# A change to a kernel

A Trainium2 kernel in raw Bass. Each change is traced through the code before it is run; then its result is given, and at the end why.

## The inputs

From the reference program:

~~~python
kernel_name = 'mk_decoder_postln_d1_seqx_r4_445c36'
~~~

The reference program's inputs, by name, type and shape:

~~~text
x: float32 [4, 512, 512]
ctx_1024: float32 [4, 512, 256]
L0_attn_log_decay: float32 [16]
L0_attn_Wq: float32 [512, 512]
L0_attn_Wk: float32 [512, 512]
L0_attn_Wv: float32 [512, 512]
L0_attn_Wo: float32 [512, 512]
L0_attn_Wg1: float32 [512, 32]
L0_attn_Wg2: float32 [32, 512]
L0_attn_norm_w: float32 [512]
L0_xattn_Wq: float32 [128, 256]
L0_xattn_bq: float32 [128]
L0_xattn_Wk: float32 [128, 256]
L0_xattn_bk: float32 [128]
L0_ffn_gate_w: float32 [512, 1536]
L0_ffn_up_w: float32 [512, 1536]
L0_ffn_down_w: float32 [1536, 512]
L0_ffn_gate_scale: float32 [1536]
L0_ffn_up_scale: float32 [1536]
L0_ffn_down_scale: float32 [512]
~~~

## The kernel

This version passes the check below. Parts that the changes do not touch are left out, as marked.

~~~python
from contextlib import ExitStack
import concourse.bass as bass
from concourse import mybir
F32 = mybir.dt.float32
F32R = mybir.dt.float32r
F16 = mybir.dt.float16
BF16 = mybir.dt.bfloat16
U32 = mybir.dt.uint32
I32 = mybir.dt.int32
ALU = mybir.AluOpType
ACT = mybir.ActivationFunctionType
AX_X = mybir.AxisListType.X
P = 128
B, N, D = 4, 512, 512
H, HD = 16, 32
C = N // P
K = D // P
G = K
# ... lines 19 to 27 left out
PA_USES = C + C + 2 * G
B5_USES = 1 + 3 * G
# ... lines 30 to 33 left out
def build(nc, x, ctx_in, ld, wq, wk, wv, wo, wg1, wg2, nw, xwq, xbq, xwk, xbk,
# ... lines 35 to 42 left out
    with ExitStack() as top:
# ... lines 44 to 56 left out
        with ExitStack() as ph:
# ... lines 58 to 60 left out
            for w in ("wq", "wk", "wv"):
# ... lines 62 to 81 left out
            state = s1("state", [P, C - 1, HD])
            state_d = s1("state_d", [P, HD])
            state_bd = s1("state_bd", [P, C - 1, J, HD])
            decay = s1("decay", [P, G, J, P])
            qdec = s1("qdec", [P, G, P])
            kdec = s1("kdec", [P, G, P])
            cdec = s1("cdec", [P, G, HD])
# ... lines 89 to 108 left out
            ldp = s1("ldp", [P, G])
            ldn = s1("ldn", [P, G])
            ld127 = s1("ld127", [P, G])
            nw_p = s1("nw_p", [P, K])
            wq_raw = wdn[:, 4:12, :].rearrange("p f d -> p (f d)").bitcast(F32).rearrange("p (k d) -> p k d", k=K)
            wk_raw = v[:]
# ... lines 115 to 122 left out
            wq_loaded, wk_loaded, wv_loaded, wo_loaded = (
                sem("wq_loaded"), sem("wk_loaded"), sem("wv_loaded"), sem("wo_loaded"))
# ... lines 125 to 129 left out
            wqk_hi_done, wqk_lo_done, wvo_hi_done, wg_hi_done, wlo_done = (
                sem("wqk_hi_done"), sem("wqk_lo_done"), sem("wvo_hi_done"), sem("wg_hi_done"), sem("wlo_done"))
# ... lines 132 to 134 left out
            y_loaded = [sem(f"y{i}_loaded") for i in range(2)]
            x1_stored = [sem(f"x1_{i}_stored") for i in range(2)]
            raw_loaded = [sem(f"raw{i}_loaded") for i in range(2)]
            magic_exp, magic_ready, raw_added, prep_done = (
                sem("magic_exp"), sem("magic_ready"), sem("raw_added"), sem("prep_done"))
            pa_ps, pa_done, xth_done, tanh_done = sem("pa_ps"), sem("pa_done"), sem("xth_done"), sem("tanh_done")
            b5_ps, b5_done, g1h_done = sem("b5_ps"), sem("b5_done"), sem("g1h_done")
            qhi_done, q_split, khi_done, k_split = sem("qhi_done"), sem("q_split"), sem("khi_done"), sem("k_split")
            kd_ready, qd_ready = sem("kd_ready"), sem("qd_ready")
            sc_ps, probs_done, pv_done, og_done = sem("sc_ps"), sem("probs_done"), sem("pv_done"), sem("og_done")
            state_step, state_ready = sem("state_step"), sem("state_ready")
            sq_ready, ss_ready = sem("sq_ready"), sem("ss_ready")
            ss_scaled, rs_ready, ogn_ready = sem("ss_scaled"), sem("rs_ready"), sem("ogn_ready")
            ot_ps, oth_done, ot_done, wo_ps, y_done = (
                sem("ot_ps"), sem("oth_done"), sem("ot_done"), sem("wo_ps"), sem("y_done"))
# ... lines 150 to 157 stand in the diff
                return PA_USES * b + n + 1
            def pa_read(b, n):
                return 2 + PA_USES * b + n + 1
            G1, KN, ST, GA = 0, 1, 2, 3
            def b5_result(b, n):
                return B5_USES * b + n + 1
            def b5_free(b, n):
                return B5_USES * b + n + 1
            def b5_read(b, n):
                return 1 + B5_USES * b + n + 1
            def heads(b, nb):
# ... lines 169 to 198 stand in the diff
                return st
# ... lines 200 to 209 stand in the diff
                    ("X", "at", 2, 3), ("X", "squares"), ("X", "x1t", 0, 1), ("turned", b, 0), ("X", "x1t", 2, 3), ("out", b, 0),
                    ("turned", b, 1), ("X", "xm", 0), ("out", b, 1), ("turned", b, 2), ("X", "xm", 1), ("out", b, 2),
# ... lines 212 to 218 stand in the diff
                with eng.Fori(0, B - 1) as i:
                    for st in heads(i, i + 1) + outputs_and_values(i, i + 1):
                        stage(*st)
                for st in last_batch():
                    if st[0] == "X":
                        x_stage(0, st[1:])
                    else:
                        stage(*st)
                pipeline(eng, x_stage, inner_tile, down_tile)
            def run_loads(sp, stage, first_loads, loop):
# ... lines 229 to 235 stand in the diff
                with sp.Fori(0, B - 1) as i:
                    for st in heads(i, i + 1) + outputs_and_values(i, i + 1):
                        stage(*st)
                for st in last_batch():
                    if st[0] == "X":
                        x_stage(0, st[1:])
                    else:
                        stage(*st)
                loop()
        with ExitStack() as ph:
            def s2(name, shape, dt=F32):
                return sb(name, shape, dt, ph)
            xw_raw = s2("xw_raw", [P, 2, CTX])
            cn = s2("cn", [P, C, CTX])
            xw_hi = s2("xw_hi", [P, 2, KC, P], F32R)
# ... lines 251 to 329 left out
            def sync_phase2(sp):
                def first_loads():
                    sp.wait_ge(pa_ps, PA_USES * (B + 1))
                    sp.dma_start(xw_raw[:, 0, :], xwq).then_inc(xw_loaded, 16)
                    sp.dma_start(xw_raw[:, 1, :], xwk).then_inc(xw_loaded, 16)
                    sp.dma_start(cn[:], ctx_t[0]).then_inc(cn_loaded, 16)
                    for s in x1_stored:
                        sp.wait_ge(s, 16 + 32)
                    for t in range(C):
                        sp.dma_start(x1n[:, t, :], x1_dram[t]).then_inc(x1_loaded[t], 16)
                    sp.dma_start(xb[:, 0:1], xbq.rearrange("(p a) -> p a", a=1)).then_inc(xb_loaded, 16)
                    sp.dma_start(xb[:, 1:2], xbk.rearrange("(p a) -> p a", a=1)).then_inc(xb_loaded, 16)
                    sp.dma_start(gs[:], gate_s.rearrange("(f p) -> p f", p=P), allow_slow_non_contiguous=True).then_inc(sc_loaded, 16)
                    sp.dma_start(us[:], up_s.rearrange("(f p) -> p f", p=P), allow_slow_non_contiguous=True).then_inc(sc_loaded, 16)
                def store(i, t):
                    sp.wait_ge(out_ready, i * C + t + 1)
                    sp.dma_start(out_t[i * C + t], y3[:, t, :]).then_inc(out_stored[t], 16)
                def loop():
                    sp.wait_ge(x1_ready, B * C)
                    sp.dma_start(down_b[:], down_s.rearrange("(a n) -> a n", a=1).to_broadcast([P, D])
                                 ).then_inc(down_loaded, 16)
                    for s in x1_stored:
                        sp.wait_ge(s, 16 + 16 * B * C // 2)
                    with sp.Fori(0, B - 1) as i:
                        sp.wait_ge(xp_ps, xp_result(i, CT + KC - 1))
                        sp.dma_start(cn[:], ctx_t[i + 1]).then_inc(cn_loaded, 16)
                        for t in range(C):
                            sp.wait_ge(xp_done, xp_read(i, XM + t))
                            sp.dma_start(x1n[:, t, :], x1_dram[(i + 1) * C + t]).then_inc(x1_loaded[t], 16)
# ... lines 359 to 362 left out
                    for t in range(C):
                        sp.wait_ge(out_stored[t], 16 * (B + 1))
                return first_loads, loop
            def gpsimd_phase2(pool):
# ... lines 367 to 373 left out
                def x_stage(b, st):
                    if st[0] == "weights":
                        pool.sem_inc(flo_done, 2)
# ... lines 377 to 380 left out
                    elif st[0] == "squares":
                        pool.wait_ge(og_done, 1 + B * G)
# ... lines 383 to 405 left out
            def scalar_phase2(act):
# ... lines 407 to 411 left out
                def x_stage(b, st):
# ... lines 413 to 418 left out
                    elif st[0] == "squares":
                        act.wait_ge(og_done, 1 + B * G)
# ... lines 421 to 466 left out
            def tensor_phase2(pe):
                def column_norms():
                    pe.wait_ge(const2, 3)
                    pe.wait_ge(og_done, 1 + B * G)
# ... lines 471 to 483 left out
                def three(out_, a_hi, a_lo, b_hi, b_lo, ks):
                    for k in ks:
                        for q, (a, bb) in enumerate(((a_hi, b_hi), (a_hi, b_lo), (a_lo, b_hi))):
# ... lines 487 to 495 left out
                def x_stage(b, st):
                    if st[0] == "weights":
                        pe.wait_ge(xw_loaded, 32)
                        pe.wait_ge(pa_done, 2 + PA_USES * B)
# ... lines 500 to 546 left out
                def inner_tile(i, f):
# ... lines 548 to 550 left out
                    for w, (first_bank, ready) in enumerate(((0, g_ps), (2, u_ps))):
                        for k in range(K):
                            for q, xt in enumerate((x2t_hi, x2t_lo)):
# ... lines 554 to 556 left out
                def down_tile(i, t):
# ... lines 558 to 561 left out
                    for f in range(FT):
                        for q, fa in enumerate((fu_hi, fu_lo)):
# ... lines 564 to 567 left out
            def vector_phase2(dve):
# ... lines 569 to 583 left out
                def finish_scales():
# ... lines 585 to 589 left out
                    dve.sem_inc(back_done, 1)
# ... lines 591 to 613 left out
                def x_stage(b, st):
                    if st[0] == "weights":
                        dve.sem_inc(xp_done, 2)
                        dve.sem_inc(gu_done, 2)
                        dve.sem_inc(dn_done, 2)
                        for t in range(C):
                            dve.sem_inc(out_stored[t], 16)
# ... lines 621 to 635 left out
                    elif st[0] == "squares":
                        dve.wait_ge(og_done, 1 + B * G)
# ... lines 638 to 713 left out
                    if t >= 1:
                        stats3(i, t - 1)
                    if t >= 2:
                        norm3(i, t - 2)
                    if t == C - 1:
                        stats3(i, t)
                        norm3(i, t - 1)
                        norm3(i, t)
                return x_stage, inner_tile, down_tile
        with nc.Block() as block:
            @block.sync
            def _(sp):
                sp.dma_start(ldb[:], ld.rearrange("(a h) -> a h", a=1).to_broadcast([P, H])
                             ).then_inc(ld_loaded, 16)
                for j in range(J):
# ... lines 729 to 735 stand in the diff
                    n = b * PREP + r
                    if r < 6:
                        src = (gate_t, up_t)[r // 3][b, :, (r % 3) * 512:(r % 3 + 1) * 512]
                    else:
                        src = down_t[b * 3 + (r - 6)]
                    sp.wait_ge(prep_done, n + 1 if r == 0 else n)
                    sp.dma_start(raw[:, r % 2, :], src).then_inc(raw_loaded[r % 2], 16)
                def load_y(b, c):
                    sp.wait_ge(x1_stored[c % 2], 32 * b + 16 * (c // 2) + 16)
                    sp.dma_start(y[:, c % 2, :], x_t[b * C + c]).then_inc(y_loaded[c % 2], 16)
                def store_x1(b, c):
                    sp.wait_ge(x1_ready, b * C + c + 1)
                    sp.dma_start(x1_dram[b * C + c], y[:, c % 2, :]).then_inc(x1_stored[c % 2], 16)
                def stage(name, b, *a):
                    if name == "x":
                        t = a[0]
                        if isinstance(b, int) and t < 2:
                            load_x(b, t)
                        if t >= 2:
                            sp.wait_ge(pa_ps, pa_result(b, t - 2))
                            load_x(b, t)
                        if isinstance(b, int) and t == 3:
# ... lines 758 to 764 stand in the diff
                        elif a[0] == PREP - 1 and not isinstance(b, int):
                            load_raw(b + 1, 0)
                            load_raw(b + 1, 1)
                    elif name == "scores" and a == (0, 1):
                        if not isinstance(b, int):
                            for t in range(2):
                                sp.wait_ge(pa_ps, pa_result(b, t + 2))
                                load_x(b + 1, t)
                    elif name == "scores" and a == (G - 1, 0):
                        sp.wait_ge(wlo_done, K + 3)
                        load_y(b, 0)
                        load_y(b, 1)
                    elif name == "out" and a[0] >= 1:
                        store_x1(b, a[0] - 1)
                        if a[0] + 1 < C:
                            load_y(b, a[0] + 1)
                    elif name == "end":
                        store_x1(b, C - 1)
                run_loads(sp, stage, *sync_phase2(sp))
            @block.gpsimd
            def _(pool):
                nc.gpsimd.memset(ident[:], 0.0).then_inc(ident_zero, 1)
                nc.gpsimd.iota(diff_i, pattern=[[1, P]], base=0, channel_multiplier=-1).then_inc(iota_done, 1)
                nc.gpsimd.iota(ramp_i, pattern=[[1, P]], base=0, channel_multiplier=0).then_inc(iota_done, 1)
                pool.wait_ge(ident_zero, 1)
                nc.gpsimd.affine_select(out=ident[:], in_=ident[:], compare_op=ALU.not_equal, fill=1.0,
                                        base=0, pattern=[[-1, P]], channel_multiplier=1).then_inc(const_done, 1)
                pool.sem_inc(prep_done, 1)
                nc.gpsimd.memset(neg_half[:], -0.5)
                nc.gpsimd.memset(eps_tile[:], EPS)
                nc.gpsimd.memset(eps_group[:], EPS * GROUP_SCALE)
                nc.gpsimd.memset(blocks_of_4[:], 1.0).then_inc(blocks_step, 1)
                pool.wait_ge(blocks_step, 1)
                nc.gpsimd.affine_select(out=blocks_of_4[:], in_=blocks_of_4[:], compare_op=ALU.is_ge, fill=0.0,
                                        base=0, pattern=[[-HD, J], [0, HD]], channel_multiplier=1
                                        ).then_inc(blocks_step, 1)
                pool.wait_ge(blocks_step, 2)
                nc.gpsimd.affine_select(out=blocks_of_4[:], in_=blocks_of_4[:], compare_op=ALU.is_ge, fill=0.0,
                                        base=HD - 1, pattern=[[HD, J], [0, HD]], channel_multiplier=-1
                                        ).then_inc(blocks_step, 1)
                for h in range(H):
                    pool.wait_ge(masks_exp, h + 1)
                    dh = decay[:, h // J, h % J, :]
                    nc.gpsimd.affine_select(out=dh, in_=dh, compare_op=ALU.is_ge,
                                            fill=0.0, base=0, pattern=[[1, P]], channel_multiplier=-1
                                            ).then_inc(masks_done, 1)
# ... lines 811 to 823 left out
                    pool.wait_ge(wvo_hi_done, K + k + 1)
                    nc.gpsimd.tensor_tensor(w_lo["wo"][:, k, :], wo_raw[:, k, :], f32v(w_hi["wo"][:, k, :]),
                                            ALU.subtract).then_inc(wlo_done, 1)
                pool.wait_ge(tables_done, 1)
                def stage(name, b, *a):
                    if name == "prep":
                        r = a[0]
                        pool.wait_ge(magic_ready, b * PREP + r + 1)
                        piece = raw[:, r % 2, :]
                        nc.gpsimd.tensor_tensor(piece, piece, magic[:], ALU.add).then_inc(raw_added, 1)
                        pool.wait_ge(raw_added, b * PREP + r + 1)
                        if r < 6:
                            dst = wgu[:, r // 3, b, (r % 3) * 512:(r % 3 + 1) * 512]
                        else:
                            dst = wdn[:, b * 3 + (r - 6), :]
# ... lines 839 to 849 stand in the diff
                        else:
                            pool.wait_ge(pa_done, pa_read(b, V0 + C - 1))
                        nc.gpsimd.tensor_tensor(
                            qd[:], qf[:, P:N].rearrange("p (c s) -> p c s", c=C - 1),
                            qdec[:, g, :].unsqueeze(1).to_broadcast([P, C - 1, P]), ALU.mult).then_inc(qd_ready, 1)
                    elif name == "norm":
                        g = a[0]
                        n = b * G + g + 1
                        pool.wait_ge(ss_ready, n)
                        nc.gpsimd.tensor_tensor(ss_e[:], ss[:], eps_group[:], ALU.add).then_inc(ss_scaled, 1)
                        pool.wait_ge(ss_scaled, n)
                        nc.gpsimd.tensor_tensor(rs[:], ss_e[:], neg_half[:], ALU.pow).then_inc(rs_ready, 1)
                        pool.wait_ge(rs_ready, n)
                        o4 = og[:, :, g * P:(g + 1) * P].rearrange("p c (j e) -> p c j e", j=J)
                        rs4 = rs[:].rearrange("p (c j) -> p c j", c=C).unsqueeze(3).to_broadcast([P, C, J, HD])
                        nc.gpsimd.tensor_tensor(o4, o4, rs4, ALU.mult).then_inc(ogn_ready, 1)
                    elif name == "out":
                        n = b * C + a[0] + 1
                        pool.wait_ge(mv_ready, n)
                        nc.gpsimd.tensor_tensor(var_e[:], mv[:, 1:2], eps_tile[:], ALU.add
                                                ).then_inc(var_ready, 1)
                        pool.wait_ge(var_ready, n)
                        nc.gpsimd.tensor_tensor(rstd[:], var_e[:], neg_half[:, 0:1], ALU.pow
                                                ).then_inc(rstd_ready, 1)
                run(pool, stage, *gpsimd_phase2(pool))
            @block.scalar
            def _(act):
                act.dma_start(wv_raw, wv.rearrange("(k p) n -> p k n", p=P)).then_inc(wv_loaded, 16)
                act.dma_start(nw_p[:], nw.rearrange("(k p) -> p k", p=P), allow_slow_non_contiguous=True
# ... lines 879 to 890 left out
                for g in range(G):
                    nc.scalar.activation(qdec[:, g, :], ramp, ACT.Exp, scale=ldp[:, g:g + 1],
                                         bias=ldp[:, g:g + 1])
                    mm = nc.scalar.activation(kdec[:, g, :], ramp, ACT.Exp, scale=ldn[:, g:g + 1],
                                              bias=ld127[:, g:g + 1])
                mm.then_inc(tables_done, 1)
                for w, w_raw, loaded, count in (("wv", wv_raw, wv_loaded, 16), ("wo", wo_raw, wo_scaled, K)):
                    act.wait_ge(loaded, count)
                    for k in range(K):
                        nc.scalar.activation(w_hi[w][:, k, :], w_raw[:, k, :], ACT.Copy).then_inc(wvo_hi_done, 1)
                def stage(name, b, *a):
                    if name == "x":
                        t = a[0]
                        act.wait_ge(pa_ps, pa_result(b, t))
                        nc.scalar.activation(xt_hi[:, :, t * P:(t + 1) * P],
# ... lines 906 to 912 stand in the diff
                        if name == "q" and (a[0] > 0 or not isinstance(b, int)):
                            act.wait_ge(q_split, m - 1)
                            act.wait_ge(qd_ready, m - 1)
                        if name == "k" and (a[0] > 0 or not isinstance(b, int)):
                            act.wait_ge(k_split, m - 1)
                            act.wait_ge(kd_ready, m - 1)
                        nc.scalar.activation(dst, bank[n % 2][:], ACT.Tanh, scale=0.5).then_inc(tanh_done, 1)
                        if name == "q":
                            act.wait_ge(pa_done, pa_read(b, n))
                            if a[0] == 0 and isinstance(b, int):
                                act.wait_ge(qb_zero, 2)
                            for j in range(J):
                                r = slice(j * HD, (j + 1) * HD)
                                mm = nc.scalar.activation(qb_hi[r, :, j % 2, :],
                                                          qf[r, :].rearrange("p (c s) -> p c s", c=C), ACT.Copy)
                                mm.then_inc(qhi_done, 1)
                        elif name == "k":
                            act.wait_ge(pa_done, pa_read(b, n))
# ... lines 931 to 934 left out
                    elif name == "gated":
                        n = b * G + a[0] + 1
# ... lines 937 to 939 left out
                    elif name == "k_turned":
# ... lines 941 to 944 left out
                    elif name == "gate":
                        n = 3 * a[0] + GA
                        act.wait_ge(b5_ps, b5_result(b, n))
                        act.wait_ge(og_done, b * G + a[0] + 1)
# ... lines 949 to 956 left out
            def _(pe):
                pe.sem_inc(pa_ps, PA_USES)
                def values_wait(b, g, c):
                    if c == 0:
                        pe.wait_ge(og_done, b * G + g + 1)
                    pe.wait_ge(probs_done, 2 + b * 16 + g * 4 + 2 * (c // 2) + 2)
                    if c == 1:
                        pe.wait_ge(qd_ready, b * G + g + 1)
                        pe.wait_ge(state_ready, b * G + g + 1)
# ... lines 966 to 971 left out
                                          v[:, c, cols], start=(c + j == 0), stop=(c == C - 1 and j == J - 1),
                                          skip_group_check=True)
                    if j == J - 1:
                        mm.then_inc(pv_done, 1)
                def stage(name, b, *a):
                    first_batch = isinstance(b, int) and b == 0
                    if name == "x":
                        t = a[0]
                        if first_batch and t == 0:
                            pe.wait_ge(const_done, 1)
                        pe.wait_ge(xin_loaded[t % 2], 32 * b + 16 * (t // 2 + 1))
                        pe.wait_ge(pa_done, pa_free(b, t))
                        for k in range(K):
                            mm = nc.tensor.transpose(bank[t % 2][:, k * P:(k + 1) * P],
                                                     xin[:, t % 2, k * P:(k + 1) * P], ident[:])
# ... lines 987 to 997 stand in the diff
                            values_wait(*between)
                        for k in range(K):
                            for i, (wt, xt) in enumerate(((w_hi, xt_hi), (w_hi, xt_lo), (w_lo, xt_hi))):
                                mm = nc.tensor.matmul(bank[n % 2][:], wt["w" + name][:, k, g * P:(g + 1) * P],
                                                      xt[:, k, :], start=(k + i == 0), stop=(k == K - 1 and i == 2))
                            if k == K - 1:
                                mm.then_inc(pa_ps, 1)
                            if between:
                                value(*between, k)
                    elif name == "v":
                        t = a[0]
                        n = V0 + t
                        if first_batch and t == 0:
                            pe.wait_ge(wlo_done, K)
                        pe.wait_ge(pa_done, pa_free(b, n))
                        for k in range(K):
                            for i, (xt, wt) in enumerate(((xt_hi, w_hi), (xt_hi, w_lo), (xt_lo, w_hi))):
# ... lines 1015 to 1017 left out
                    elif name == "g1":
# ... lines 1019 to 1021 left out
                        for k in range(K):
                            for i, (wt, xt) in enumerate(((wg1_hi, xt_hi), (wg1_hi, xt_lo), (wg1_lo, xt_hi))):
# ... lines 1024 to 1026 left out
                    elif name == "scores":
                        g, w = a
                        if w == 0:
                            pe.wait_ge(q_split, b * G + g + 1)
                            pe.wait_ge(k_split, b * G + g + 1)
                        pe.wait_ge(probs_done, b * 16 + g * 4 + w * 2 + 2)
                        for c2 in range(2):
                            ch = slice((2 * w + c2) * P, (2 * w + c2 + 1) * P)
                            for i, (kt, qb) in enumerate(((kt_hi, qb_hi), (kt_hi, qb_lo), (kt_lo, qb_hi))):
                                for p in range(2):
                                    r = slice(p * 2 * HD, (p + 1) * 2 * HD)
                                    mm = nc.tensor.matmul(bank[2 + p][:, c2 * 2 * P:(c2 + 1) * 2 * P], kt[r, ch],
                                                          qb[r, 2 * w + c2, :, :], start=(i == 0), stop=(i == 2))
                                    if c2 == 1 and i == 2:
                                        mm.then_inc(sc_ps, 1)
                    elif name == "values":
                        g, c = a
                        values_wait(b, g, c)
                        for j in range(J):
                            value(b, g, c, j)
                    elif name == "k_turned":
                        g = a[0]
                        pe.wait_ge(kd_ready, b * G + g + 1)
                        pe.wait_ge(b5_done, b5_free(b, 3 * g + KN))
                        for c in range(C - 1):
                            mm = nc.tensor.transpose(bank[5][:, c * P:(c + 1) * P], kd[:, c, :], ident[:])
# ... lines 1053 to 1058 stand in the diff
                                cols = slice((g * J + j) * HD, (g * J + j + 1) * HD)
                                mm = nc.tensor.matmul(bank[5][j * HD:(j + 1) * HD, c * HD:(c + 1) * HD],
                                                      kn[:, c, j * HD:(j + 1) * HD], v[:, c, cols],
                                                      start=True, stop=True)
                        mm.then_inc(b5_ps, 1)
                    elif name == "gate":
                        g = a[0]
                        pe.wait_ge(b5_done, b5_free(b, 3 * g + GA))
                        for c in range(C):
                            mm = nc.tensor.matmul(bank[5][:, c * P:(c + 1) * P], g1_st[:, c * P:(c + 1) * P],
                                                  wg2_st[:, g * P:(g + 1) * P], start=True, stop=True)
                        mm.then_inc(b5_ps, 1)
                    elif name == "turned":
                        c = a[0]
                        pe.wait_ge(ogn_ready, b * G + G)
                        pe.wait_ge(ot_done, b * C + c + 1)
# ... lines 1075 to 1078 left out
                    elif name == "out":
# ... lines 1080 to 1084 left out
                        for k in range(K):
                            for i, (ot, wt) in enumerate(((ot_hi, w_hi), (ot_hi, w_lo), (ot_lo, w_hi))):
# ... lines 1087 to 1089 left out
                run(pe, stage, *tensor_phase2(pe))
            @block.vector
            def _(dve):
                dve.sem_inc(pa_done, 2)
                dve.sem_inc(b5_done, 1)
                dve.sem_inc(probs_done, 2)
                dve.sem_inc(og_done, 1)
                dve.sem_inc(ot_done, 1)
                dve.sem_inc(y_done, 1)
                dve.sem_inc(x1_stored[0], 16)
                dve.sem_inc(x1_stored[1], 16)
                dve.wait_ge(iota_done, 2)
                nc.vector.tensor_scalar(diff, diff_i, 0.0, None, ALU.max).then_inc(ramps_done, 1)
                nc.vector.tensor_copy(ramp, ramp_i).then_inc(ramps_done, 1)
                for qb in (qb_hi, qb_lo):
                    nc.vector.memset(f32v(qb[:]), 0.0).then_inc(qb_zero, 1)
# ... lines 1106 to 1112 stand in the diff
                    for k in range(K):
                        dve.wait_ge(wqk_hi_done, i * K + k + 1)
                        nc.vector.tensor_tensor(w_lo[w][:, k, :], w_raw[:, k, :], f32v(w_hi[w][:, k, :]),
                                                ALU.subtract).then_inc(wqk_lo_done, 1)
                dve.wait_ge(g1raw_loaded, 64)
                nc.vector.tensor_copy(wg1_hi[:], g1raw).then_inc(wg_hi_done, 1)
                dve.wait_ge(g2raw_loaded, 64)
                nc.vector.tensor_copy(wg2_st[:], g2raw).then_inc(wg_hi_done, 1)
                dve.wait_ge(small_loaded, 16)
                dve.wait_ge(wo_loaded, 16)
                for k in range(K):
                    nc.vector.tensor_scalar(wo_raw[:, k, :], wo_raw[:, k, :], nw_p[:, k:k + 1],
                                            GROUP_SCALE ** 0.5 / 16, ALU.mult, ALU.mult).then_inc(wo_scaled, 1)
                dve.wait_ge(tables_done, 1)
                nc.vector.tensor_copy(cdec[:], qdec[:, :, P - 1:P].to_broadcast([P, G, HD])).then_inc(tables_done, 1)
                def x1(b, c):
                    dve.wait_ge(rstd_ready, b * C + c + 1)
                    nc.vector.tensor_scalar(y[:, c % 2, :], y[:, c % 2, :], mv[:, 0:1], rstd[:],
                                            ALU.subtract, ALU.mult).then_inc(x1_ready, 1)
                def stage(name, b, *a):
                    if name == "prep":
                        r = a[0]
                        n = b * PREP + r + 1
                        dve.wait_ge(prep_done, n)
                        dve.wait_ge(raw_loaded[r % 2], 16 * (b * (PREP // 2 + (r + 1) % 2) + r // 2 + 1))
                        nc.vector.tensor_scalar(magic[:].bitcast(U32), raw[:, r % 2, :].bitcast(U32), 0x7F800000, None,
                                                ALU.bitwise_and).then_inc(magic_exp, 1)
                        dve.wait_ge(magic_exp, n)
                        nc.vector.tensor_scalar(magic[:], magic[:], 2.0 ** -6, 1.5 * 2.0 ** 20, ALU.max, ALU.mult
                                                ).then_inc(magic_ready, 1)
                    elif name == "x":
                        t = a[0]
                        dve.wait_ge(xth_done, b * C + t + 1)
                        sl = (slice(None), slice(None), slice(t * P, (t + 1) * P))
# ... lines 1147 to 1153 stand in the diff
                        nc.vector.scalar_tensor_tensor(out=dst, in0=dst, scalar=1.0, in1=bank[n % 2][:],
                                                       op0=ALU.add, op1=ALU.mult).then_inc(pa_done, 1)
                        if name == "q":
                            for j in range(J):
                                r = slice(j * HD, (j + 1) * HD)
                                dve.wait_ge(qhi_done, (m - 1) * J + j + 1)
                                mm = nc.vector.tensor_tensor(qb_lo[r, :, j % 2, :],
                                                             qf[r, :].rearrange("p (c s) -> p c s", c=C),
                                                             f32v(qb_hi[r, :, j % 2, :]), ALU.subtract)
                            mm.then_inc(q_split, 1)
                        elif name == "k":
                            dve.wait_ge(khi_done, m)
                            nc.vector.tensor_tensor(kt_lo[:], kf[:], f32v(kt_hi[:]), ALU.subtract
                                                    ).then_inc(k_split, 1)
                    elif name == "g1":
# ... lines 1169 to 1174 left out
                    elif name == "scores":
# ... lines 1176 to 1188 left out
                    elif name == "state":
                        g = a[0]
                        n = (b * G + g) * 5
                        dve.wait_ge(b5_ps, b5_result(b, 3 * g + ST))
                        nc.vector.tensor_copy(state[:, 0, :], bank[5][:, 0:HD]).then_inc(state_step, 1)
                        for c in range(1, C - 1):
                            dve.wait_ge(state_step, n + 2 * c - 1)
                            nc.vector.tensor_tensor(state_d[:], state[:, c - 1, :], cdec[:, g, :], ALU.mult
                                                    ).then_inc(state_step, 1)
                            dve.wait_ge(state_step, n + 2 * c)
                            mm = nc.vector.tensor_tensor(state[:, c, :], bank[5][:, c * HD:(c + 1) * HD],
                                                         state_d[:], ALU.add)
                            mm.then_inc(state_step, 1)
                        dve.wait_ge(state_step, n + 5)
                        dve.sem_inc(b5_done, 1)
                        nc.vector.tensor_tensor(
                            state_bd[:], state[:].unsqueeze(2).to_broadcast([P, C - 1, J, HD]),
                            blocks_of_4[:].unsqueeze(1).to_broadcast([P, C - 1, J, HD]), ALU.mult
                            ).then_inc(state_ready, 1)
                    elif name == "gated":
                        g = a[0]
                        dve.wait_ge(b5_done, b5_read(b, 3 * g + GA))
                        dve.wait_ge(pv_done, b * 16 + 4 * g + 4)
                        nc.vector.scalar_tensor_tensor(out=og[:, :, g * P:(g + 1) * P], in0=gt[:], scalar=1.0,
                                                       in1=bank[4][:].rearrange("p (c d) -> p c d", c=C),
                                                       op0=ALU.add, op1=ALU.mult).then_inc(og_done, 1)
                    elif name == "norm":
                        g = a[0]
                        dve.wait_ge(sq_ready, b * G + g + 1)
                        nc.vector.tensor_reduce(ss[:], osq[:].rearrange("p c (j e) -> p (c j) e", j=J), AX_X,
                                                ALU.add).then_inc(ss_ready, 1)
                    elif name == "turned":
                        c = a[0]
                        dve.wait_ge(oth_done, b * C + c + 1)
                        nc.vector.tensor_tensor(ot_lo[:], bank[6][:].rearrange("p (k c) -> p k c", k=K),
                                                f32v(ot_hi[:]), ALU.subtract).then_inc(ot_done, 1)
                    elif name == "out":
                        c = a[0]
                        n = b * C + c + 1
                        if c >= 1:
                            x1(b, c - 1)
                        dve.wait_ge(wo_ps, n)
                        dve.wait_ge(y_loaded[c % 2], 32 * b + 16 * (c // 2 + 1))
                        nc.vector.tensor_tensor(y[:, c % 2, :], bank[7][:], y[:, c % 2, :], ALU.add
                                                ).then_inc(y_done, 1)
                        dve.wait_ge(y_done, 1 + n)
                        nc.vector.bn_stats(bst[:], y[:, c % 2, :])
# ... lines 1236 to 1244 left out
def kernel(**inputs):
# ... lines 1246 to 1251 left out
    for name in _INS:
        a = _np.ascontiguousarray(inputs[name])
        arrays[f"in_{name}_dram"] = a
        args.append(nc.dram_tensor(f"in_{name}_dram", a.shape, _mybir.dt.from_np(a.dtype), kind="ExternalInput").ap())
    args.append(nc.dram_tensor("out_0_dram", (B, N, D), _mybir.dt.float32, kind="ExternalOutput").ap())
# ... lines 1257 to 1259 left out
~~~

## The check

Each version is built for the chip and then run in the instruction-level simulator with its race detector on. The run must end, and the outputs must be finite and agree with the reference within bounds. A version can fail by a data race, a semaphore race, a deadlock, NaN or inf, wrong values, a read of memory that it has not written, or a refusal by the build. The simulator fills memory that was never written with NaN and refuses most reads of bytes that still belong to an earlier tile.

## Change 1, to the kernel above

~~~diff
--- before.py
+++ after.py
@@ -150,8 +150,10 @@
             mv_ready, var_ready, rstd_ready, x1_ready = (
                 sem("mv_ready"), sem("var_ready"), sem("rstd_ready"), sem("x1_ready"))
             V0 = C + 2
-            def qn(g):
-                return C if g == 0 else V0 + C + 2 * (g - 1)
+            def pa_use(name, i):
+                if name == "v":
+                    return V0 + i
+                return (C if i == 0 else V0 + C + 2 * (i - 1)) + (name == "q")
             def pa_result(b, n):
                 return PA_USES * (b + 1) + n + 1
             def pa_free(b, n):
@@ -169,30 +171,26 @@
                 st = []
                 for g in range(G):
                     if g >= 1:
-                        st += [("scores", b, g, 0), ("values", b, g - 1, 3), ("gated", b, g - 1), ("prep", b, 2 * g)]
-                        st.append(("k_turned", b, g))
-                    st += [("scores", b, g, 1), ("state", b, g)]
+                        st += [("scores", b, g, 0), ("state", b, g)]
+                    st += [("prep", b, 2 * g + 1), ("scores", b, g, 1)]
                     if g >= 1:
                         st.append(("norm", b, g - 1))
-                    st.append(("prep", b, 2 * g + 1))
                     if g < G - 1:
-                        st += [("q", b, g + 1, (b, g, 0)), ("k", b, g + 1, None), ("values", b, g, 1),
-                               ("gate", b, g), ("values", b, g, 2)]
+                        st += [("k", b, g + 1, None), ("prep", b, 2 * g + 2), ("q", b, g + 1, (b, g, 0)),
+                               ("values", b, g, 1), ("gate", b, g), ("values", b, g, 2),
+                               ("k_turned", b, g + 1), ("values", b, g, 3), ("gated", b, g)]
                     elif nb is not None:
                         st += [("x", nb, 0), ("x", nb, 1), ("values", b, g, 0), ("x", nb, 2), ("x", nb, 3),
-                               ("gate", b, g), ("q", nb, 0, (b, g, 1)), ("prep", b, 2 * g + 2),
-                               ("k", nb, 0, (b, g, 2)), ("values", b, g, 3)]
-                    else:
-                        st += [("values", b, g, 0), ("values", b, g, 1), ("prep", b, 2 * g + 2), ("gate", b, g),
-                               ("values", b, g, 2), ("values", b, g, 3)]
-                return st + [("gated", b, G - 1)]
+                               ("gate", b, g), ("k", nb, 0, (b, g, 1)), ("prep", b, 2 * g + 2),
+                               ("q", nb, 0, (b, g, 2)), ("values", b, g, 3), ("gated", b, g)]
+                return st
             def outputs_and_values(b, nb):
                 outs = [] if b is None else [
                     [], [("turned", b, 0)], [("out", b, 0), ("turned", b, 1)],
                     [("out", b, 1), ("turned", b, 2)], [("out", b, 2), ("turned", b, 3)], [("out", b, 3), ("end", b)]]
                 ins = [] if nb is None else [
                     [("g1", nb)], [("v", nb, 0), ("prep", nb, 0), ("v", nb, 1)], [("v", nb, 2)], [("v", nb, 3)],
-                    [("scores", nb, 0, 0)], [("k_turned", nb, 0)]]
+                    [("k_turned", nb, 0), ("scores", nb, 0, 0)], [("state", nb, 0)]]
                 st = [] if b is None else [("norm", b, G - 1)]
                 for i in range(6):
                     st += (ins[i] if ins else []) + (outs[i] if outs else [])
@@ -200,10 +198,8 @@
             def last_batch():
                 b, g = B - 1, G - 1
                 st = heads(b, None)
-                cut = st.index(("prep", b, 2 * g + 1)) + 1
-                loads = st.index(("k", b, g, None)) + 1
-                st = st[:loads] + [("X", "loads")] + st[loads:cut]
-                return st + [
+                loads = st.index(("q", b, g, (b, g - 1, 0))) + 1
+                return st[:loads] + [("X", "loads")] + st[loads:] + [
                     ("X", "weights"), ("values", b, g, 0), ("X", "ctx"), ("values", b, g, 1), ("gate", b, g),
                     ("X", "qk"), ("values", b, g, 2), ("prep", b, 2 * g + 2), ("values", b, g, 3),
                     ("X", "en", 0, 1), ("gated", b, g), ("norm", b, g), ("X", "en", 2, 3), ("X", "at", 0, 1),
@@ -212,7 +208,7 @@
                     ("turned", b, 3), ("X", "xm", 2), ("out", b, 3), ("end", b), ("X", "norms"), ("X", "xm", 3),
                     ("X", "x2t", 0, 1), ("X", "scales"), ("X", "x2t", 2, 3)]
             def run(eng, stage, x_stage, inner_tile, down_tile):
-                for st in [("x", 0, t) for t in range(C)] + [("q", 0, 0, None), ("k", 0, 0, None)]:
+                for st in [("x", 0, t) for t in range(C)] + [("k", 0, 0, None), ("q", 0, 0, None)]:
                     stage(*st)
                 for st in outputs_and_values(None, 0):
                     stage(*st)
@@ -229,7 +225,7 @@
                 def x_stage(b, st):
                     if st[0] == "loads":
                         first_loads()
-                for st in [("x", 0, t) for t in range(C)] + [("q", 0, 0, None), ("k", 0, 0, None)]:
+                for st in [("x", 0, t) for t in range(C)] + [("k", 0, 0, None), ("q", 0, 0, None)]:
                     stage(*st)
                 for st in outputs_and_values(None, 0):
                     stage(*st)
@@ -729,7 +725,7 @@
                     sp.dma_start(ldp[j * HD:(j + 1) * HD, :],
                                  ld.rearrange("(g j) -> j g", j=J)[j:j + 1, :].to_broadcast([HD, G]),
                                  allow_slow_non_contiguous=True).then_inc(ld_loaded, 16)
-                sp.dma_start(wq_raw, wq.rearrange("(k p) n -> p k n", p=P)).then_inc(wq_loaded, 16)
+                sp.dma_start(wk_raw, wk.rearrange("(k p) n -> p k n", p=P)).then_inc(wk_loaded, 16)
                 def load_x(b, t):
                     sp.dma_start(xin[:, t % 2, :], x_t[b * C + t]).then_inc(xin_loaded[t % 2], 16)
                 def load_raw(b, r):
@@ -758,7 +754,7 @@
                             load_raw(b, 0)
                             load_raw(b, 1)
                         if isinstance(b, int) and t == 1:
-                            sp.dma_start(wk_raw, wk.rearrange("(k p) n -> p k n", p=P)).then_inc(wk_loaded, 16)
+                            sp.dma_start(wq_raw, wq.rearrange("(k p) n -> p k n", p=P)).then_inc(wq_loaded, 16)
                     elif name == "prep":
                         if a[0] + 2 < PREP:
                             load_raw(b, a[0] + 2)
@@ -839,11 +835,11 @@
                         nc.gpsimd.tensor_tensor(dst, piece, magic[:], ALU.subtract).then_inc(prep_done, 1)
                     elif name == "k":
                         g = a[0]
-                        pool.wait_ge(pa_done, pa_read(b, qn(g) + 1))
+                        pool.wait_ge(pa_done, pa_read(b, pa_use("k", g)))
                         nc.gpsimd.tensor_tensor(
                             kd[:], kf[:, 0:(C - 1) * P].rearrange("p (c s) -> p c s", c=C - 1),
                             kdec[:, g, :].unsqueeze(1).to_broadcast([P, C - 1, P]), ALU.mult).then_inc(kd_ready, 1)
-                    elif name == "k_turned":
+                    elif name == "state":
                         g = a[0]
                         if g >= 1:
                             pool.wait_ge(pv_done, b * 16 + 4 * g)
@@ -906,7 +902,7 @@
                                              bank[t % 2][:].rearrange("p (k c) -> p k c", k=K), ACT.Copy
                                              ).then_inc(xth_done, 1)
                     elif name in ("q", "k", "v"):
-                        n = {"q": qn(a[0]), "k": qn(a[0]) + 1, "v": V0 + a[0]}[name]
+                        n = pa_use(name, a[0])
                         m = b * G + a[0] + 1
                         dst = {"q": qf[:], "k": kf[:], "v": v[:, a[0], :]}[name]
                         act.wait_ge(pa_ps, pa_result(b, n))
@@ -987,11 +983,11 @@
                         mm.then_inc(pa_ps, 1)
                     elif name in ("q", "k"):
                         g = a[0]
-                        n = qn(g) + (name == "k")
-                        if name == "q" and g == 0:
+                        n = pa_use(name, g)
+                        if name == "k" and g == 0:
                             pe.wait_ge(pa_done, pa_read(b, C - 1))
                         if first_batch and g == 0:
-                            pe.wait_ge(wqk_lo_done, K if name == "q" else 2 * K)
+                            pe.wait_ge(wqk_lo_done, K if name == "k" else 2 * K)
                         pe.wait_ge(pa_done, pa_free(b, n))
                         between = a[1]
                         if between:
@@ -1053,6 +1049,8 @@
                         mm.then_inc(b5_ps, 1)
                     elif name == "state":
                         g = a[0]
+                        if g == 0:
+                            pe.wait_ge(pa_done, pa_read(b, V0 + C - 1))
                         pe.wait_ge(b5_done, b5_read(b, 3 * g + KN))
                         for c in range(C - 1):
                             for j in range(J):
@@ -1106,7 +1104,7 @@
                 dve.wait_ge(ld_loaded, 16 * (1 + J))
                 nc.vector.tensor_scalar(ldn[:], ldp[:], -1.0, None, ALU.mult).then_inc(ldn_done, 1)
                 nc.vector.tensor_scalar(ld127[:], ldp[:], float(P - 1), None, ALU.mult).then_inc(ldn_done, 1)
-                for i, (w, w_raw, loaded) in enumerate((("wq", wq_raw, wq_loaded), ("wk", wk_raw, wk_loaded))):
+                for i, (w, w_raw, loaded) in enumerate((("wk", wk_raw, wk_loaded), ("wq", wq_raw, wq_loaded))):
                     dve.wait_ge(loaded, 16)
                     for k in range(K):
                         nc.vector.tensor_copy(w_hi[w][:, k, :], w_raw[:, k, :]).then_inc(wqk_hi_done, 1)
@@ -1147,7 +1145,7 @@
                         nc.vector.tensor_tensor(xt_lo[sl], bank[t % 2][:].rearrange("p (k c) -> p k c", k=K),
                                                 f32v(xt_hi[sl]), ALU.subtract).then_inc(pa_done, 1)
                     elif name in ("q", "k", "v"):
-                        n = {"q": qn(a[0]), "k": qn(a[0]) + 1, "v": V0 + a[0]}[name]
+                        n = pa_use(name, a[0])
                         m = b * G + a[0] + 1
                         dst = {"q": qf[:], "k": kf[:], "v": v[:, a[0], :]}[name]
                         dve.wait_ge(tanh_done, b * 12 + n - C + 1)
~~~

### Trace

1. Hunks in order.
 - `qn` becomes `pa_use`: k takes PA use C+..., q the next one (banks 0/1, `pa_ps`, `pa_done`).
 - `heads`: state, prep, k, q, k_turned, values 3 and gated are reordered (banks 0 to 5, kd, qd, kn, state_bd).
 - `outputs_and_values`: k_turned 0 goes before scores 0,0, and state 0 is appended.
 - `last_batch`: the cut is gone and "loads" follows q.
 - `run` and `run_loads`: k before q.
 - sync: the wk load (into v) and the wq load (into wdn 4:12) swap places.
 - gpsimd: the "k" wait uses `pa_use`, and the qd product moves from stage k_turned to stage state.
 - scalar and vector: n comes from `pa_use`.
 - tensor: the first waits go to k, and state 0 gains a `pa_done` wait.
 - vector preamble: wk is split before wq.

2. PA numbering. C=4, V0=6, PA_USES=16. x is 0..3, k0=4, q0=5, v=6..9, k1=10, q1=11, k2=12, q2=13, k3=14, q3=15. The stage lists issue exactly this order in the prologue, in `heads`, and for nb (k nb,0 then q nb,0, then v). `pa_free(b,n)` is 16b+n+1 against an initial 2, so it requires use n-2, the last user of the same bank. The tanh count `b * 12 + n - C + 1` gives 1 for k0 and 2 for q0, as Act issues them. `first_loads` waits for 16(B+1), which equals pa_result(B-1,15), now q3. This closes.

3. Stage multiplicity. Prep 0 is in `outputs_and_values`. g=0 gives 1,2; g=1 gives 3,4; g=2 gives 5,6; g=3 gives 7, then 8 beside k(nb,0) or in the last list. All nine come in order. With `nb` None and g=3, `heads` adds only scores 3,0, state 3, prep 7, scores 3,1 and norm 2; the rest is in `last_batch`, including gated 3. The tuple `("q", b, g, (b, g - 1, 0))` with g=3 is what g=2 appends, so `st.index` succeeds.

4. Weights. Neither DMA position has a semaphore wait ahead of it on sync: stages x 0 and x 1 call only `load_x`. The swap therefore loses no ordering. DVE waits for wk, raises `wqk_lo_done` to 4, then wq to 8. PE k0 waits K=4 and q0 waits 8. wk_raw is v; the first v write is Act's tanh after `pa_ps` of use 6, which PE issues after q0's wait for 8, so DVE has finished reading v. wdn rows 4 and up are first written by a later batch's prep, behind DVE's own prep stages. Closed.

5. Bank 5. Uses per batch are g1=0, KN=3g+1, ST=3g+2, GA=3g+3. The list gives g1, k_turned 0, state 0, gate 0, k_turned 1, state 1, gate 1, up to gate 3, then the next g1. For k_turned 1, `b5_free` is 13b+5 = initial 1 + uses 0..3, which includes gate 0. gated 0 waits `b5_read(b, 3)` = 13b+5 as well, which k_turned 1 can only push higher. The increments are serial because each PE use waits for its predecessor.

6. kn and kd. PE issues k_turned g+1 after state g, so a later kn write follows state's reads through `b5_ps`. kd for g+1 is written after `pa_done` of k(g+1); PE issued those matmuls after k_turned g, and MATMULs complete in program order as the Trainium skill's TensorE page states. kf is rewritten only after `k_split` and `kd_ready` reach m-1.

7. Does the qd product still see a finished qf? Formerly the preceding pool stage "k" waited for use k, which came after q. Now `pool.wait_ge(pa_done, pa_read(b, pa_use("k", g)))` covers only k, one short of q. For g=0 the state stage waits for V0+C-1 = use 9, above q0=5: closed. For g>=1 only `pool.wait_ge(pv_done, b * 16 + 4 * g)` stands. DVE's q(g) write must be reached through PE's values(g-1,3).

8. Following it for g=1: Act stage q(1) executes `act.wait_ge(pa_done, pa_read(b, n))` with n=11, which is DVE's final qf write. Act then goes to gate 0, later in its list. PE's k_turned 1 waits for `b5_done` 13b+5, which includes gate 0's read. Act's gate stage waits for `b5_ps` and `og_done`, the latter being the guard for writing gt; its increment is in left-out lines, but DVE's gated wait on `b5_read(..GA)` before reading gt fits only an increment by that gate stage. PE then issues values(0,3), whose completion makes `pv_done` 16b+4. Thus qf write, Act wait, gate 0, k_turned 1, values 0,3, pool. g=2 (q n=13, gate 1, k_turned 2) and g=3 (q n=15, gate 2, k_turned 3) repeat it. The suspicion closes transitively.

9. WAR on qd: values(g-1,3) is its last reader, covered by `pv_done`; for g=0, PE's v3 comes after values(b-1,3,3). WAR on qf: Act q waits `qd_ready` and `q_split` m-1; qd of g is produced at state g, before q(g+1) in pool's list.

10. state_bd is read by values(g-1,1..3). DVE state g now follows gated g-1, which waits `pv_done` 16b+4g. For state(nb,0), gated(b,3) is earlier. PE state reads v: for g=0 the new wait on use 9 covers the last v write. PE's value stages follow DVE's scores stage, itself after v3. v of nb is rewritten after `pa_ps` of v(nb,t), behind values(b,3,3).

11. kt and qb are rewritten by Act and DVE after `pa_ps` of k(g+1) and q(g+1), both issued by PE after scores g,1; g=3 to nb is the same. DVE's writes of the probability buffers and the waits before them are in left-out lines; scores g,0 on DVE now follows gated g-1, hence all values of g-1, an earlier and stronger order than before.

12. Deadlock search, middle trip g=1. PE: scores 1,0 needs q_split and k_split; state 1 needs Act's kn copy; k2 needs use 10 done, q2 needs use 11. Inside q2, values(1,0) needs `og_done` for gated 0, already in DVE's past. values(1,1) needs qd at pool state 1 (pv_done of group 0, past) and state_ready. k_turned 2 needs kd from pool k2, which needs DVE k2. Pool before it meets prep 3 and norm 0; DVE has both before k2 as well. No edge points to a later stage. For nb, k(nb,0) carries values(b,3,1), needing qd of state 3, past.

13. Sync: prep r loads raw r+2 after prep_done for r, with r+2 needed two preps later. At prep 8 it waits for 9(b+1)+1, met by pool's prep 8 after k(nb,0); x loads for nb 2,3 precede. In the last trip prep 6 now precedes "loads"; raw 8 is requested there. Closed.

14. Phase 2 overlays: `first_loads` still waits for every PA matmul. "weights" still follows scores 3,1 and state 3, and prep 7 is earlier than before. kd's last read, k_turned 3, also moved earlier. The exact overlay addresses are left out; no printed line loses a wait there. PE's "weights" stage waits on `2 + PA_USES * B` before it writes bank 0, unchanged.

15. Weighing: nothing printed fails. The riskiest access is pool's read of qf at stage state for g>=1, closed by Act's `pa_done` wait before gate g-1 and PE's `b5_free` wait at k_turned g. The remaining doubt lies in left-out waits. The forecast is a pass.

Verdict before the run: it passes the check (chance of passing: 86 in 100).

### Result

The version failed with a data race.

~~~text
RaceCondition: Single-core race (core 0)
WRITE(ss) without proper synchronization with prior op READ(ss) which is Pool instruction #73, but this WRITE is only synchronized with Pool instructions through #72.
Prior Instruction I-633 :  PL TensorTensor wait:S[ss_ready]>=R[Pool_tmp_630] out=[dt.float32@ss_e_set:[[16, 128], [1, 16]]] in=[dt.float32@ss_set:[[16, 128], [1, 16]], dt.float32@eps_group_set:[[16, 128], [1, 16]]] op=AluOpType.add  update:S[ss_scaled]++1
Current Instruction I-4660 : DVE TensorReduce wait:S[sq_ready]>=R[DVE_tmp_4497] out=[dt.float32@ss_set:[[16, 128], [1, 16]]] in=[dt.float32@osq_set:[[512, 128], [32, 16], [1, 32]]] op=AluOpType.add axis=AxisListType.X  update:S[ss_ready]++1
~~~

## Trying a fix

DVE's `tensor_reduce` overwrites `ss` while Pool instruction #73, the `ss_e` add of an earlier norm, may still read it; DVE is ordered only behind Pool #72. `sq_ready` does not cover that add. The order came from preps: DVE's prep r waits for Pool's prep r-1. Before, norm 2 was followed by prep 7 and prep 8, so DVE's prep 8 wait covered norm 2. The change moved `("prep", b, 2 * g + 1)` ahead of norm g-1, leaving only prep 8 between norms 2 and 3; its wait reaches Pool's prep 7, just before norm 2's add. A repair must order norm g's write after add g-1. `ss_scaled` counts those adds, so waiting for b*G+g keeps the new stage order. Norm 0 stays covered by preps 0 and 1.

~~~diff
--- before.py
+++ after.py
@@ -1214,4 +1214,6 @@
                         g = a[0]
                         dve.wait_ge(sq_ready, b * G + g + 1)
+                        if g >= 1:
+                            dve.wait_ge(ss_scaled, b * G + g)
                         nc.vector.tensor_reduce(ss[:], osq[:].rearrange("p c (j e) -> p (c j) e", j=J), AX_X,
                                                 ALU.add).then_inc(ss_ready, 1)
~~~

`ss_scaled` rises once per norm, on the instruction that reads `ss`, so b*G+g counts exactly the adds before norm g. Pool's add g-1 needs only DVE's earlier reduce and earlier stages, so no cycle arises. Pool waits on each `ss_scaled` increment itself before the next, so later increments are ordered. The remaining risk is another buffer, in left-out lines, that relied on the same prep order and was hidden by this stop. Chance of passing: 86 in 100.

The patched version passed the check.

The pass confirms that the wait on `ss_scaled` restores the missing order and the check found no second fault behind it; the patched version was not run on a chip. It cures the fault and keeps every stage where the change put it. For norms 1 and 2 the wait repeats an order that the preps already give. The try names norms 2 and 3 as the pair; the message names no groups, so that rests on the recount.

## Why change 1 failed

An engine may overwrite a buffer only after a semaphore orders the write behind the other engine's last read. The Trainium skill's architecture overview calls unsynchronised access to the same memory a real hazard. `sq_ready` guards the input of the reduction, not its output; before the change `prep_done` gave the return order by accident of the stage list. A chip could therefore take wrong statistics (not run).

The trace in hindsight. No step visited `ss`. Step 3 listed "g=3 gives 7, then 8" and checked only that each prep occurs once and in order. It did not ask what prep's old place after norm had ordered. Step 12 named "prep 3 and norm 0" only to look for a deadlock. Step 9 checked overwrites of qd and qf but not the single buffer handed from DVE to Pool in "norm".

The printed DVE stage shows one wait, on `sq_ready`, and Pool's increment of `ss_scaled` had no printed waiter except Pool. DVE's wait at prep 8 is for 9b+9, the initial 1 plus the preps up to 7. That arithmetic was available before the run.

Step 15 is false where it says "nothing printed fails" and leaves doubt only in left-out waits: the missing return wait shows in the printed "norm" stages. Step 8 holds if "its increment" is read as the gate stage's increment of `b5_done`, which is left out; the increment of `og_done` is printed in DVE's "gated".

To carry over. When a change reorders the stages of a shared stage list, take each single buffer passed between two engines without a return semaphore, find the unrelated handshake that ordered its reuse, and recount that handshake for the last group as well as a middle one.
